# Rescheduled expert-weight loading and hi/lo splitting across the SP, Pool, ACT, DVE and PE streams, with a reordered layer-norm and h-split and extra PE warm-up

A Trainium2 kernel in raw Bass, reviewed for correctness before it was run.

## The reference

~~~python
import numpy as np
import jax
import jax.numpy as jnp
def _softmax(x, axis=-1):
    return jax.nn.softmax(x, axis=axis)
def _gelu(x):
    return jax.nn.gelu(x, approximate=True)
def _silu(x):
    return jax.nn.silu(x)
def _sigmoid(x):
    return jax.nn.sigmoid(x)
def _layernorm(x, axis=-1, eps=1e-05):
    m = jnp.mean(x, axis=axis, keepdims=True)
    v = jnp.var(x, axis=axis, keepdims=True)
    return (x - m) / jnp.sqrt(v + eps)
def _scatter_add(tgt, idx, src, axis=0):
    return tgt.at[idx].add(src)
def _segment_sum(src, seg, n):
    return jax.ops.segment_sum(src, seg, n)
kernel_name = 'mk_cond_seq_d1_seqx_r4_e78fef'
def setup_inputs(seed: int=0):
    np.random.seed(seed)
    _w = jnp.asarray
    def _rec_inputs():
        import jax
        import jax.numpy as jnp
        _rk = jax.random.key(seed)
        x = -0.0002928 + 1 * jax.random.normal(jax.random.fold_in(_rk, 1), (32, 64, 256), jnp.float32)
        _lenS = 64 - jax.random.randint(jax.random.fold_in(_rk, 7), (32,), 0, max(1, 64 // 4) + 1, jnp.int32)
        _lenS2 = 64 - jax.random.randint(jax.random.fold_in(_rk, 8), (32,), 0, max(1, 64 // 4) + 1, jnp.int32)
        itok_B_0_7 = jax.random.randint(jax.random.fold_in(_rk, 11), (32,), 0, 8, jnp.int32)
        return (x, itok_B_0_7)
    x, itok_B_0_7 = _rec_inputs()
    def _L0_cond_setup():
        import jax, jax.numpy as jnp
        import numpy as np
        E, H, I = (8, 256, 1024)
        B, S = (4, 256)
        LN_EPS = 1e-12
        key = jax.random.key(seed)
        ks = jax.random.split(key, 8)
        x = jax.random.normal(ks[0], (B, S, H), dtype=jnp.float32)
        expert_idx = jax.random.randint(ks[1], (B,), 0, E, dtype=jnp.int64)
        Wi = jax.random.normal(ks[2], (E, H, I), dtype=jnp.float32) * 0.02
        bi = jnp.zeros((E, I), dtype=jnp.float32)
        Wo = jax.random.normal(ks[3], (E, I, H), dtype=jnp.float32) * 0.02
        bo = jnp.zeros((E, H), dtype=jnp.float32)
        gamma = jnp.ones((E, H), dtype=jnp.float32)
        beta = jnp.zeros((E, H), dtype=jnp.float32)
        return {'input_tensor': x, 'expert_idx': expert_idx, 'Wi': Wi, 'bi': bi, 'Wo': Wo, 'bo': bo, 'gamma': gamma, 'beta': beta}
    _L0_cond_all = _L0_cond_setup()
    _L0_cond_in = {k: v for k, v in _L0_cond_all.items() if k in ('Wi', 'bi', 'Wo', 'bo', 'gamma', 'beta')}
    del _L0_cond_all
    return {'x': x, 'itok_B_0_7': itok_B_0_7, 'L0_cond_Wi': _L0_cond_in['Wi'], 'L0_cond_bi': _L0_cond_in['bi'], 'L0_cond_Wo': _L0_cond_in['Wo'], 'L0_cond_bo': _L0_cond_in['bo'], 'L0_cond_gamma': _L0_cond_in['gamma'], 'L0_cond_beta': _L0_cond_in['beta']}
def reference(x, itok_B_0_7, L0_cond_Wi, L0_cond_bi, L0_cond_Wo, L0_cond_bo, L0_cond_gamma, L0_cond_beta):
    import jax
    import jax.numpy as jnp
    def _L0_cond_ref(input_tensor, expert_idx, Wi, bi, Wo, bo, gamma, beta):
        import jax, jax.numpy as jnp
        import numpy as np
        E, H, I = (8, 256, 1024)
        B, S = (4, 256)
        LN_EPS = 1e-12
        Wi_b = Wi[expert_idx]
        bi_b = bi[expert_idx]
        Wo_b = Wo[expert_idx]
        bo_b = bo[expert_idx]
        g_b = gamma[expert_idx]
        be_b = beta[expert_idx]
        h = jax.nn.gelu(jnp.einsum('bsh,bhi->bsi', input_tensor, Wi_b) + bi_b[:, None, :], approximate=False)
        o = jnp.einsum('bsi,bih->bsh', h, Wo_b) + bo_b[:, None, :]
        r = o + input_tensor
        mu = jnp.mean(r, axis=-1, keepdims=True)
        var = jnp.mean(jnp.square(r - mu), axis=-1, keepdims=True)
        y = (r - mu) * jax.lax.rsqrt(var + LN_EPS)
        return y * g_b[:, None, :] + be_b[:, None, :]
    x = _L0_cond_ref(x, itok_B_0_7, L0_cond_Wi, L0_cond_bi, L0_cond_Wo, L0_cond_bo, L0_cond_gamma, L0_cond_beta)
    return x
_drawn_inputs = setup_inputs
def setup_inputs(seed=0):
    import zlib
    import numpy as np
    out = dict(_drawn_inputs(seed))
    spreads = {'L0_cond_bi': (0.0, 0.1),
     'L0_cond_bo': (0.0, 0.1),
     'L0_cond_gamma': (1.0, 0.2),
     'L0_cond_beta': (0.0, 0.1)}
    factors = {}
    for name, (base, spread) in spreads.items():
        noise = np.random.default_rng([zlib.crc32(name.encode()), seed]).standard_normal(out[name].shape)
        drawn = base * np.exp(spread * noise) if base else spread * noise
        out[name] = jnp.asarray(drawn.astype(out[name].dtype))
    for name, factor in factors.items():
        out[name] = (out[name] * factor).astype(out[name].dtype)
    return out
~~~

## The kernel before

This version passed the check below.

~~~python
from contextlib import ExitStack
import concourse.bass as bass
from concourse import mybir
FP32 = mybir.dt.float32
FP32R = mybir.dt.float32r
I32 = mybir.dt.int32
ALU = mybir.AluOpType
ACT = mybir.ActivationFunctionType
P = 128
LN_EPS = 1e-12
def expert_ffn(nc, x, idx, Wi, bi, Wo, bo, gamma, beta, out):
    B, S, H = x.shape
    E, _, I = Wi.shape
    TILE = P // S
    QUAD = 2 * TILE
    N = QUAD * S
    HC, IC = H // P, I // P
    MAX_BLOCKS = (B + (QUAD - 1) * E) // QUAD
    BLOCKS = MAX_BLOCKS + 1
    STORE_LAG = 4
    WARM_UP = 12
    PIECES = 4
    PER = 2 * IC // PIECES
    LN_STEPS = 4
    assert TILE == 2
    T_BEGIN, T_END, T_WORD = 0, E, 2 * E
    SECOND = B
    THERE = (B * B, 2 * B * B)
    EXPERT = 4 * B * B
    T_ALL = T_WORD + 2 * BLOCKS
    ctx = ExitStack()
    with ctx:
        def sb(name, shape, dt=FP32):
            return ctx.enter_context(nc.sbuf_tensor(name, shape, dt))
        def pb(name, shape, dt=FP32):
            return ctx.enter_context(nc.psum_tensor(name, shape, dt))
        def sem(name):
            return ctx.enter_context(nc.semaphore(name))
        wi_in = sb("wi_in", [P, 2, HC, I])
        wi_hi = sb("wi_hi", [P, 2, HC, I], FP32R)
        wi_lo = sb("wi_lo", [P, 2, HC, I], FP32R)
        wo_in = sb("wo_in", [P, 2, IC, H])
        wo_hi = sb("wo_hi", [P, 2, IC, H], FP32R)
        wo_lo = sb("wo_lo", [P, 2, IC, H], FP32R)
        x_in = sb("x_in", [P, 2, 2, H])
        xs = sb("xs", [P, BLOCKS + 1, 2, H])
        xT_hi = sb("xT_hi", [P, HC, N], FP32R)
        xT_lo = sb("xT_lo", [P, HC, N], FP32R)
        h = sb("h", [P, IC, N])
        h_hi = sb("h_hi", [P, IC, N], FP32R)
        h_lo = sb("h_lo", [P, IC, N], FP32R)
        biT = sb("biT", [P, E * IC])
        bi_rows = sb("bi_rows", [E * IC, P])
        bo_bc = sb("bo_bc", [P, E, H])
        gamma_bc = sb("gamma_bc", [P, E, H])
        beta_bc = sb("beta_bc", [P, E, H])
        ident = sb("ident", [P, P])
        r = sb("r", [P, H])
        centred = sb("centred", [P, H])
        stats = sb("stats", [P, 6])
        meanvar = sb("meanvar", [P, 2])
        var_eps = sb("var_eps", [P, 1])
        minus_half = sb("minus_half", [P, 1])
        rstd = sb("rstd", [P, 1])
        scratch = sb("scratch", [P, 1])
        idx_i = sb("idx_i", [B, 1], I32)
        idx_f = sb("idx_f", [B, 1])
        expert_iota = sb("expert_iota", [B, E])
        slot_iota = sb("slot_iota", [B, 2 * TILE * BLOCKS])
        sample_iota = sb("sample_iota", [B, 1])
        before = sb("before", [B, B])
        ones = sb("ones", [B, B])
        onehot = sb("onehot", [B, E])
        padded_i = sb("padded_i", [B, E], I32)
        blocks_i = sb("blocks_i", [B, E], I32)
        nblocks = sb("nblocks", [B, E])
        ends = sb("ends", [B, 2 * E])
        place = sb("place", [B, E])
        placed = sb("placed", [B, E])
        slot_of = sb("slot_of", [B, 1])
        code = sb("code", [B, TILE])
        flagged = sb("flagged", [B, 1])
        perm = sb("perm", [B, 2 * TILE * BLOCKS])
        table = sb("table", [1, T_ALL], I32)
        preact = pb("preact", [P, IC // 2, 512])
        sums_ps = pb("sums_ps", [P, 2, 512])
        xT_ps = pb("xT_ps", [P, 512])
        tab_ps = pb("tab_ps", [P, 512])
        def xs_rows(n, tile):
            return xs[:, bass.ds(n, 1), tile, :].rearrange("p o h -> p (o h)")
        def sums(tile):
            return sums_ps[:, tile, 0:H]
        def preact_chunk(c):
            return preact[:, c // 2, (c % 2) * N:(c % 2 + 1) * N]
        def piece(part, i):
            tile, half = i // 2, i % 2
            return part[:, half * PER:(half + 1) * PER, tile * P:(tile + 1) * P]
        idx_loaded = sem("idx_loaded")
        bi_loaded = sem("bi_loaded")
        bo_loaded = sem("bo_loaded")
        rows_loaded = [sem(f"rows_loaded{e}") for e in range(0, E, 2)]
        wi_loaded = [sem(f"wi_loaded{e}") for e in range(E)]
        wo_loaded = [sem(f"wo_loaded{s}") for s in range(2)]
        wi_hi_done = sem("wi_hi_done")
        wi_lo_done = sem("wi_lo_done")
        wo_hi_done = sem("wo_hi_done")
        wo_lo_done = sem("wo_lo_done")
        first_x_loaded = sem("first_x_loaded")
        x_loaded = sem("x_loaded")
        const_step = sem("const_step")
        sort_step = sem("sort_step")
        ranked = sem("ranked")
        permuted = sem("permuted")
        table_ready = sem("table_ready")
        biT_ps_ready = sem("biT_ps_ready")
        biT_ready = sem("biT_ready")
        xT_ps_ready = sem("xT_ps_ready")
        xT_hi_done = sem("xT_hi_done")
        xT_ready = sem("xT_ready")
        preact_ready = sem("preact_ready")
        gelu_done = sem("gelu_done")
        h_hi_done = sem("h_hi_done")
        h_lo_done = sem("h_lo_done")
        h_used = sem("h_used")
        x_biased = sem("x_biased")
        sums_free = sem("sums_free")
        ln_step = sem("ln_step")
        var_ready = sem("var_ready")
        rstd_ready = sem("rstd_ready")
        y_ready = sem("y_ready")
        stored = sem("stored")
        block = ctx.enter_context(nc.Block())
        def load_wi(eng, e):
            if e >= 2:
                eng.wait_ge(wi_lo_done, e - 1)
            eng.dma_start(wi_in[:, e % 2, :, :], Wi[e, :, :].rearrange("(k p) n -> p k n", p=P)).then_inc(wi_loaded[e], 16)
        def load_wo(eng, e):
            if e >= 2:
                eng.wait_ge(wo_lo_done, e - 1)
            eng.dma_start(wo_in[:, e % 2, :, :], Wo[e, :, :].rearrange("(c p) n -> p c n", p=P)).then_inc(wo_loaded[e % 2], 16)
        def load_rows(eng, dst, src, e0, e1, done):
            eng.dma_start(dst[:, e0:e1, :].rearrange("p e h -> p (e h)"),
                          src[e0:e1, :].rearrange("e h -> (e h)").partition_broadcast(P)).then_inc(done, 16)
        def load_gamma_beta(eng, e):
            load_rows(eng, gamma_bc, gamma, e, e + 2, rows_loaded[e // 2])
            load_rows(eng, beta_bc, beta, e, e + 2, rows_loaded[e // 2])
        def is_first(t):
            return isinstance(t, int) and t == 0
        def x_tile(t, tile):
            return x_in[:, 1 if is_first(t) else 0, tile, :]
        def load_block(eng, t, tiles=(0, 1)):
            if not isinstance(t, int):
                eng.wait_ge(x_biased, t * 2)
                eng.wait_ge(xT_ps_ready, t)
            for tile in tiles:
                w = word(eng, t, tile)
                for half in range(TILE):
                    eng.dma_start(x_tile(t, tile)[half * S:(half + 1) * S, :],
                                  x[bass.ds(sample(w, half), 1), :, :].rearrange("o s h -> (o s) h")).then_inc(
                                      first_x_loaded if is_first(t) else x_loaded, 16)
        def store_half(eng, n, tile, half, b):
            eng.dma_start(out[bass.ds(b, 1), :, :].rearrange("o s h -> (o s) h"),
                          xs_rows(n, tile)[half * S:(half + 1) * S, :]).then_inc(stored, 16)
        def entry(eng, at, hi, lo=0):
            return eng.value_load(table[0:1, bass.ds(at, 1)], min_val=lo, max_val=hi)
        def all_blocks(eng):
            return entry(eng, T_END + E - 1, MAX_BLOCKS, B // QUAD)
        def word(eng, t, tile, back=0):
            return entry(eng, t * 2 + (T_WORD + tile - 2 * back), E * EXPERT - 1)
        def sample(w, half):
            return w // SECOND % B if half else w % B
        def expert(eng, w):
            return eng.snap(w // EXPERT)
        def store_tile(eng, n, tile, w):
            for half in range(TILE):
                with eng.If(w // THERE[half] % 2 > 0):
                    store_half(eng, n, tile, half, sample(w, half))
                with eng.Else():
                    eng.nop()
        def store_block(eng, t):
            words = [word(eng, t, tile, STORE_LAG) for tile in range(2)]
            eng.wait_ge(y_ready, t * 2)
            for tile in range(2):
                store_tile(eng, t - (STORE_LAG - 1), tile, words[tile])
        @block.sync
        def _(sp):
            sp.dma_start(idx_i[:, :], idx.rearrange("(b o) -> b o", o=1)).then_inc(idx_loaded, 16)
            sp.dma_start(bi_rows[:, :], bi.rearrange("e (c p) -> (e c) p", p=P)).then_inc(bi_loaded, 16)
            sp.wait_ge(table_ready, 1)
            load_block(sp, 0, [0])
            load_block(sp, 1, [0])
            load_wi(sp, 1)
            load_rows(sp, bo_bc, bo, 0, E, bo_loaded)
            load_gamma_beta(sp, 0)
            load_wo(sp, 1)
            blocks = all_blocks(sp)
            begin = 0
            for e in range(E):
                end = entry(sp, T_END + e, MAX_BLOCKS)
                stop = sp.snap(end + (end < blocks) + 1).with_bounds(min_val=1, max_val=MAX_BLOCKS + 1)
                first = 2
                if e > 0:
                    first = sp.snap(begin + sum((begin < n) for n in range(1, 3)))
                with sp.If(first < stop):
                    with sp.Fori(first, stop) as t:
                        with sp.If(t > STORE_LAG - 1):
                            store_block(sp, t.with_bounds(min_val=STORE_LAG, max_val=MAX_BLOCKS))
                        with sp.Else():
                            sp.nop()
                        load_block(sp, t)
                    sp.nop()
                with sp.Else():
                    sp.nop()
                begin = stop
                if e + 2 < E:
                    load_wi(sp, e + 2)
                    load_wo(sp, e + 2)
            for more in range(1, STORE_LAG - 1):
                store_block(sp, blocks + more)
            w = word(sp, blocks, 0, 1)
            sp.wait_ge(y_ready, blocks * 2 + (2 * STORE_LAG - 3))
            store_tile(sp, blocks, 0, w)
            sp.wait_ge(stored, 16 * B)
        @block.gpsimd
        def _(pool):
            nc.gpsimd.iota(expert_iota[:, :], [[1, E]], base=0, channel_multiplier=0,
                           allow_small_or_imprecise_dtypes=True).then_inc(const_step, 1)
            nc.gpsimd.iota(slot_iota[:, :], [[1, 2 * TILE * BLOCKS]], base=0, channel_multiplier=0,
                           allow_small_or_imprecise_dtypes=True).then_inc(const_step, 1)
            nc.gpsimd.iota(sample_iota[:, :], [[0, 1]], base=0, channel_multiplier=1,
                           allow_small_or_imprecise_dtypes=True).then_inc(const_step, 1)
            nc.gpsimd.memset(ones[:, :], 1.0).then_inc(const_step, 1)
            nc.gpsimd.memset(ident[:, :], 0.0).then_inc(const_step, 1)
            nc.gpsimd.memset(minus_half[:, :], -0.5).then_inc(const_step, 1)
            pool.wait_ge(const_step, 6)
            nc.gpsimd.affine_select(out=before[:, :], in_=ones[:, :], compare_op=ALU.is_gt, fill=0.0, base=0,
                                    pattern=[[1, B]], channel_multiplier=-1).then_inc(const_step, 1)
            nc.gpsimd.affine_select(out=ident[:, :], in_=ident[:, :], compare_op=ALU.not_equal, fill=1.0, base=0,
                                    pattern=[[-1, P]], channel_multiplier=1).then_inc(const_step, 1)
            pool.wait_ge(table_ready, 1)
            def split_wo(e):
                pool.wait_ge(wo_hi_done, e + 1)
                nc.gpsimd.tensor_tensor(wo_lo[:, e % 2, :, :], wo_in[:, e % 2, :, :],
                                        wo_hi[:, e % 2, :, :].bitcast(FP32), ALU.subtract).then_inc(wo_lo_done, 1)
            def add_bo(t):
                e = expert(pool, word(pool, t, 0))
                if is_first(t):
                    pool.wait_ge(first_x_loaded, 16 * QUAD)
                else:
                    pool.wait_ge(x_loaded, t * (16 * QUAD))
                for tile in range(2):
                    nc.gpsimd.tensor_tensor(xs_rows(t + 1, tile), x_tile(t, tile),
                                            bo_bc[:, bass.ds(e, 1), :].rearrange("p o h -> p (o h)"),
                                            ALU.add).then_inc(x_biased, 1)
            def roots(n):
                for tile in range(2):
                    pool.wait_ge(var_ready, n * 2 + tile)
                    nc.gpsimd.tensor_tensor(rstd[:, :], var_eps[:, :], minus_half[:, :],
                                            ALU.pow).then_inc(rstd_ready, 1)
            blocks = all_blocks(pool)
            ends_of = [entry(pool, T_END + e, MAX_BLOCKS) for e in range(E)]
            split_wo(0)
            pool.wait_ge(bo_loaded, 16)
            add_bo(0)
            add_bo(1)
            for e in range(E):
                begin = ends_of[e - 1] if e else 0
                if e > 0:
                    split_wo(e)
                with pool.If(begin < ends_of[e]):
                    with pool.Fori(begin, ends_of[e]) as j:
                        with pool.If(j > 0):
                            add_bo(j + 1)
                            roots(j)
                        with pool.Else():
                            pool.nop()
                    pool.nop()
                with pool.Else():
                    pool.nop()
            roots(blocks)
        @block.scalar
        def _(act):
            load_wi(act, 0)
            load_wo(act, 0)
            act.sem_inc(gelu_done, IC)
            act.sem_inc(h_used, 2 * IC)
            act.sem_inc(preact_ready, IC)
            act.sem_inc(var_ready, 1)
            act.sem_inc(rstd_ready, 1)
            act.sem_inc(h_hi_done, PIECES)
            act.sem_inc(h_lo_done, PIECES)
            act.sem_inc(y_ready, 2 * STORE_LAG - 2)
            act.wait_ge(const_step, 8)
            nc.scalar.activation(scratch[:, :], minus_half[:, :], ACT.Gelu)
            act.wait_ge(table_ready, 1)
            load_block(act, 0, [1])
            def split_wi(e):
                act.wait_ge(wi_loaded[e], 16)
                if e >= 2:
                    act.wait_ge(preact_ready, ends_of[e - 2] * IC + IC)
                nc.scalar.activation(wi_hi[:, e % 2, :, :], wi_in[:, e % 2, :, :], ACT.Copy).then_inc(wi_hi_done, 1)
            def split_wo(e):
                act.wait_ge(wo_loaded[e % 2], 16 * (e // 2 + 1))
                if e >= 2:
                    act.wait_ge(h_used, ends_of[e - 2] * (2 * IC) + 2 * IC)
                nc.scalar.activation(wo_hi[:, e % 2, :, :], wo_in[:, e % 2, :, :], ACT.Copy).then_inc(wo_hi_done, 1)
            def gelu_block(j):
                e = expert(act, word(act, j, 0))
                for c in range(IC):
                    if c % 2 == 0:
                        act.wait_ge(preact_ready, j * IC + (IC + c + 2))
                    if c % PER == 0:
                        act.wait_ge(h_lo_done, j * PIECES + (PIECES // 2 + c // PER + 1))
                    nc.scalar.activation(h[:, c, :], preact_chunk(c), ACT.Gelu,
                                         bias=biT[:, bass.ds(e * IC + c, 1)]).then_inc(gelu_done, 1)
                for i in range(PIECES):
                    act.wait_ge(gelu_done, j * IC + (IC + (i % 2 + 1) * PER))
                    act.wait_ge(h_used, j * (2 * IC) + (i + 1) * PER)
                    nc.scalar.activation(piece(h_hi, i), piece(h, i), ACT.Copy).then_inc(h_hi_done, 1)
            split_wi(0)
            load_block(act, 1, [1])
            split_wo(0)
            act.wait_ge(biT_ready, 1)
            ends_of = []
            for e in range(E):
                begin = ends_of[e - 1] if e else 0
                ends_of.append(entry(act, T_END + e, MAX_BLOCKS))
                if e > 0:
                    split_wo(e)
                if e + 1 < E:
                    split_wi(e + 1)
                with act.If(begin < ends_of[e]):
                    with act.Fori(begin, ends_of[e]) as j:
                        gelu_block(j)
                    act.nop()
                with act.Else():
                    act.nop()
                if e % 2 == 0 and e + 2 < E:
                    load_gamma_beta(act, e + 2)
            blocks = all_blocks(act)
            w = word(act, blocks, 1, 1)
            act.wait_ge(y_ready, blocks * 2 + (2 * STORE_LAG - 2))
            store_tile(act, blocks, 1, w)
        @block.vector
        def _(dve):
            steps = [0]
            def chain(ins):
                steps[0] += 1
                ins.then_inc(sort_step, 1)
                dve.wait_ge(sort_step, steps[0])
            dve.wait_ge(idx_loaded, 16)
            dve.wait_ge(const_step, 8)
            chain(nc.vector.tensor_copy(idx_f[:, :], idx_i[:, :]))
            chain(nc.vector.tensor_scalar(onehot[:, :], expert_iota[:, :], idx_f[:, 0:1], None, ALU.is_equal))
            chain(nc.vector.tensor_scalar(flagged[:, :], sample_iota[:, :], float(THERE[0]), None, ALU.add))
            chain(nc.vector.scalar_tensor_tensor(code[:, 0:1], idx_f[:, :], float(EXPERT), flagged[:, :],
                                                 ALU.mult, ALU.add))
            chain(nc.vector.tensor_scalar(code[:, 1:2], sample_iota[:, :], float(SECOND), float(THERE[1]),
                                          ALU.mult, ALU.add))
            dve.wait_ge(ranked, 1)
            chain(nc.vector.tensor_scalar(padded_i[:, :], tab_ps[0:B, E:2 * E], float(QUAD - 1), None, ALU.add))
            chain(nc.vector.tensor_scalar(blocks_i[:, :], padded_i[:, :], QUAD.bit_length() - 1, None, ALU.logical_shift_right))
            chain(nc.vector.tensor_copy(nblocks[:, :], blocks_i[:, :]))
            chain(nc.vector.tensor_tensor_scan(ends[:, E:2 * E], ones[:, 0:E], nblocks[:, :], 0.0, ALU.mult, ALU.add))
            chain(nc.vector.tensor_tensor(ends[:, 0:E], ends[:, E:2 * E], nblocks[:, :], ALU.subtract))
            chain(nc.vector.scalar_tensor_tensor(place[:, :], ends[:, 0:E], float(QUAD), tab_ps[0:B, 0:E],
                                                 ALU.mult, ALU.add))
            chain(nc.vector.scalar_tensor_tensor(placed[:, :], place[:, :], 1.0, onehot[:, :],
                                                 ALU.mult, ALU.mult, accum_out=slot_of[:, :]))
            chain(nc.vector.tensor_scalar(perm[:, :], slot_iota[:, :], slot_of[:, 0:1], None, ALU.is_equal))
            chain(nc.vector.tensor_copy(table[0:1, T_BEGIN:T_WORD], ends[0:1, :]))
            dve.wait_ge(permuted, 1)
            nc.vector.tensor_copy(table[0:1, T_WORD:T_ALL], tab_ps[0:1, 2 * E:2 * E + 2 * BLOCKS]).then_inc(table_ready, 1)
            dve.wait_ge(table_ready, 1)
            dve.wait_ge(biT_ps_ready, 1)
            nc.vector.tensor_copy(biT[:, :], tab_ps[:, 256:256 + E * IC]).then_inc(biT_ready, 1)
            def split_xT(t):
                dve.wait_ge(xT_ps_ready, t + 1)
                transposed = xT_ps[:, 0:HC * N].rearrange("p (k n) -> p k n", k=HC)
                nc.vector.tensor_copy(xT_hi[:, :, :], transposed).then_inc(xT_hi_done, 1)
                dve.wait_ge(xT_hi_done, t + 1)
                nc.vector.tensor_tensor(xT_lo[:, :, :], transposed, xT_hi[:, :, :].bitcast(FP32),
                                        ALU.subtract).then_inc(xT_ready, 1)
            def layer_norm(n, tile, e):
                q = n * 2 + tile
                dve.wait_ge(x_biased, n * 2)
                dve.wait_ge(h_used, q * IC + IC)
                row = xs_rows(n, tile)
                nc.vector.tensor_tensor(r[:, :], sums(tile), row, ALU.add).then_inc(sums_free, 1)
                dve.wait_ge(sums_free, q + 2)
                nc.vector.bn_stats(stats[:, :], r[:, :]).then_inc(ln_step, 1)
                dve.wait_ge(ln_step, q * LN_STEPS + 1)
                dve.sem_inc(ln_step, 1)
                nc.vector.bn_aggr(meanvar[:, :], stats[:, :]).then_inc(ln_step, 1)
                dve.wait_ge(ln_step, q * LN_STEPS + 3)
                nc.vector.tensor_scalar(var_eps[:, :], meanvar[:, 1:2], LN_EPS, None, ALU.add).then_inc(var_ready, 1)
                nc.vector.scalar_tensor_tensor(centred[:, :], r[:, :], meanvar[:, 0:1],
                                               gamma_bc[:, bass.ds(e, 1), :].rearrange("p o h -> p (o h)"),
                                               ALU.subtract, ALU.mult).then_inc(ln_step, 1)
                dve.wait_ge(ln_step, q * LN_STEPS + 4)
                dve.wait_ge(rstd_ready, q)
                nc.vector.scalar_tensor_tensor(row, centred[:, :], rstd[:, 0:1],
                                               beta_bc[:, bass.ds(e, 1), :].rearrange("p o h -> p (o h)"),
                                               ALU.mult, ALU.add).then_inc(y_ready, 1)
            blocks = all_blocks(dve)
            very_last_expert = expert(dve, word(dve, blocks, 0, 1))
            ends_of = [entry(dve, T_END + e, MAX_BLOCKS) for e in range(E // 2)]
            dve.sem_inc(sums_free, 3)
            dve.sem_inc(ln_step, 2 * LN_STEPS)
            def split_wi(e):
                dve.wait_ge(wi_hi_done, e + 1)
                nc.vector.tensor_tensor(wi_lo[:, e % 2, :, :], wi_in[:, e % 2, :, :],
                                        wi_hi[:, e % 2, :, :].bitcast(FP32), ALU.subtract).then_inc(wi_lo_done, 1)
            def split_h(j, pieces):
                for i in pieces:
                    dve.wait_ge(h_hi_done, j * PIECES + (PIECES + i + 1))
                    nc.vector.tensor_tensor(piece(h_lo, i), piece(h, i), piece(h_hi, i).bitcast(FP32),
                                            ALU.subtract).then_inc(h_lo_done, 1)
            split_wi(0)
            split_xT(0)
            ends_of += [entry(dve, T_END + e, MAX_BLOCKS) for e in range(E // 2, E)]
            for e in range(E):
                begin, end = ends_of[e - 1] if e else 0, ends_of[e]
                if e + 1 < E:
                    split_wi(e + 1)
                if e % 2 == 0:
                    dve.wait_ge(rows_loaded[e // 2], 16 * 2)
                with dve.If(begin < end):
                    with dve.Fori(begin, end) as j:
                        last_expert = expert(dve, word(dve, j, 0, 1))
                        split_xT(j + 1)
                        split_h(j, (0, 1))
                        with dve.If(j > 0):
                            layer_norm(j, 0, last_expert)
                        with dve.Else():
                            dve.nop()
                        split_h(j, (2, 3))
                        with dve.If(j > 0):
                            layer_norm(j, 1, last_expert)
                        with dve.Else():
                            dve.nop()
                    dve.nop()
                with dve.Else():
                    dve.nop()
            for tile in range(2):
                layer_norm(blocks, tile, very_last_expert)
        @block.tensor
        def _(pe):
            pe.wait_ge(const_step, 8)
            pe.wait_ge(sort_step, 2)
            nc.tensor.matmul(tab_ps[0:B, 0:E], before[:, :], onehot[:, :], start=True, stop=True)
            nc.tensor.matmul(tab_ps[0:B, E:2 * E], ones[:, :], onehot[:, :], start=True, stop=True).then_inc(ranked, 1)
            pe.wait_ge(sort_step, 13)
            for half in range(TILE):
                last = nc.tensor.matmul(tab_ps[0:1, 2 * E:2 * E + 2 * BLOCKS], code[:, half:half + 1],
                                        perm[:, :].rearrange("b (t s) -> b s t", s=TILE)[:, half, :],
                                        start=(half == 0), stop=(half == TILE - 1))
            last.then_inc(permuted, 1)
            pe.wait_ge(bi_loaded, 16)
            pe.wait_ge(table_ready, 1)
            nc.tensor.transpose(tab_ps[:, 256:256 + E * IC], bi_rows[:, :],
                                ident[0:E * IC, 0:E * IC]).then_inc(biT_ps_ready, 1)
            for _ in range(WARM_UP):
                nc.tensor.matmul(preact[:, 0, 0:P], ident[:, :], ident[:, :], start=True, stop=True)
            def transpose_x(t):
                if is_first(t):
                    pe.wait_ge(first_x_loaded, 16 * QUAD)
                else:
                    pe.wait_ge(x_loaded, t * (16 * QUAD))
                    pe.wait_ge(xT_ready, t)
                for k in range(HC):
                    for tile in range(2):
                        at = k * N + tile * P
                        last = nc.tensor.transpose(xT_ps[:, at:at + P], x_tile(t, tile)[:, k * P:(k + 1) * P],
                                                   ident[:, :])
                last.then_inc(xT_ps_ready, 1)
            def first_product(j, e):
                pe.wait_ge(xT_ready, j + 1)
                for c in range(IC):
                    if c % 2 == 0:
                        pe.wait_ge(gelu_done, j * IC + (c + 2))
                    for k in range(HC):
                        for w, xT in ((wi_hi, xT_hi), (wi_hi, xT_lo), (wi_lo, xT_hi)):
                            last = nc.tensor.matmul(preact_chunk(c), w[:, e % 2, k, c * P:(c + 1) * P], xT[:, k, :],
                                                    start=(k == 0 and w is wi_hi and xT is xT_hi),
                                                    stop=(k == HC - 1 and w is wi_lo))
                    last.then_inc(preact_ready, 1)
            def second_product(n, e):
                pe.wait_ge(wo_lo_done, e + 1)
                for i in range(PIECES):
                    tile, half = i // 2, i % 2
                    chunks = range(half * PER, (half + 1) * PER)
                    if half == 0:
                        pe.wait_ge(sums_free, n * 2 + tile)
                    pe.wait_ge(h_hi_done, n * PIECES + (i + 1))
                    for c in chunks:
                        for w in (wo_hi, wo_lo):
                            nc.tensor.matmul(sums(tile), h_hi[:, c, tile * P:(tile + 1) * P], w[:, e % 2, c, :],
                                             start=(c == 0 and w is wo_hi), stop=False)
                    pe.wait_ge(h_lo_done, n * PIECES + (i + 1))
                    for c in chunks:
                        nc.tensor.matmul(sums(tile), h_lo[:, c, tile * P:(tile + 1) * P], wo_hi[:, e % 2, c, :],
                                         start=False, stop=(c == IC - 1)).then_inc(h_used, 1)
            transpose_x(0)
            last_begin, begin, end = 0, 0, entry(pe, T_END, MAX_BLOCKS)
            def second_product_of_last_expert(n, e):
                if e > 0:
                    with pe.If(last_begin < begin):
                        second_product(n, e - 1)
                    with pe.Else():
                        pe.nop()
            for e in range(E):
                if e > 0:
                    last_begin, begin, end = begin, end, entry(pe, T_END + e, MAX_BLOCKS)
                with pe.If(begin < end):
                    pe.wait_ge(wi_lo_done, e + 1)
                    with pe.Fori(begin, end) as j:
                        first_product(j, e)
                        transpose_x(j + 1)
                        with pe.If(j > begin):
                            second_product(j, e)
                        with pe.Else():
                            second_product_of_last_expert(j, e)
                            pe.nop()
                    pe.nop()
                with pe.Else():
                    second_product_of_last_expert(begin, e)
                    pe.nop()
            last_begin, begin = begin, end
            second_product_of_last_expert(begin, E)
INPUTS = ["x", "itok_B_0_7", "L0_cond_Wi", "L0_cond_bi", "L0_cond_Wo", "L0_cond_bo", "L0_cond_gamma", "L0_cond_beta"]
def kernel(**inputs):
    import numpy as np
    import concourse.bacc as bacc
    from concourse.bass_utils import run_bass_kernel_spmd
    nc = bacc.Bacc("TRN2", target_bir_lowering=False, num_devices=1)
    arrays, args = {}, []
    for name in INPUTS:
        a = np.ascontiguousarray(inputs[name])
        arrays[name + "_dram"] = a
        args.append(nc.dram_tensor(name + "_dram", a.shape, mybir.dt.from_np(a.dtype), kind="ExternalInput").ap())
    y = nc.dram_tensor("y_dram", inputs["x"].shape, FP32, kind="ExternalOutput").ap()
    expert_ffn(nc, *args, y)
    result = run_bass_kernel_spmd(nc, [arrays], core_ids=[0])
    return result.results[0]["y_dram"]
~~~

## The change

The change takes the splitting of the next expert's weights off the critical path at expert boundaries. `Wi` is fetched three experts ahead and `Wo` one ahead, and each split runs inside the first trip of an expert, behind work that is already waiting. At start-up DVE makes the first `wi_hi` copy itself, leaving ACT free for `wo_hi` of expert 0 and `wi_hi` of expert 1. Six further PE matmuls keep the array warm before the first product.

~~~diff
--- before.py
+++ after.py
@@ -187,13 +187,13 @@
             sp.dma_start(idx_i[:, :], idx.rearrange("(b o) -> b o", o=1)).then_inc(idx_loaded, 16)
             sp.dma_start(bi_rows[:, :], bi.rearrange("e (c p) -> (e c) p", p=P)).then_inc(bi_loaded, 16)
             sp.wait_ge(table_ready, 1)
             load_block(sp, 0, [0])
+            load_wi(sp, 1)
             load_block(sp, 1, [0])
-            load_wi(sp, 1)
             load_rows(sp, bo_bc, bo, 0, E, bo_loaded)
             load_gamma_beta(sp, 0)
-            load_wo(sp, 1)
+            load_wi(sp, 2)
             blocks = all_blocks(sp)
             begin = 0
             for e in range(E):
                 end = entry(sp, T_END + e, MAX_BLOCKS)
@@ -211,11 +211,12 @@
                     sp.nop()
                 with sp.Else():
                     sp.nop()
                 begin = stop
-                if e + 2 < E:
-                    load_wi(sp, e + 2)
-                    load_wo(sp, e + 2)
+                if e + 1 < E:
+                    load_wo(sp, e + 1)
+                if e + 3 < E:
+                    load_wi(sp, e + 3)
             for more in range(1, STORE_LAG - 1):
                 store_block(sp, blocks + more)
             w = word(sp, blocks, 0, 1)
             sp.wait_ge(y_ready, blocks * 2 + (2 * STORE_LAG - 3))
@@ -251,34 +252,42 @@
                 for tile in range(2):
                     nc.gpsimd.tensor_tensor(xs_rows(t + 1, tile), x_tile(t, tile),
                                             bo_bc[:, bass.ds(e, 1), :].rearrange("p o h -> p (o h)"),
                                             ALU.add).then_inc(x_biased, 1)
-            def roots(n):
-                for tile in range(2):
-                    pool.wait_ge(var_ready, n * 2 + tile)
-                    nc.gpsimd.tensor_tensor(rstd[:, :], var_eps[:, :], minus_half[:, :],
-                                            ALU.pow).then_inc(rstd_ready, 1)
+            def root(n, tile):
+                pool.wait_ge(var_ready, n * 2 + tile)
+                nc.gpsimd.tensor_tensor(rstd[:, :], var_eps[:, :], minus_half[:, :], ALU.pow).then_inc(rstd_ready, 1)
             blocks = all_blocks(pool)
             ends_of = [entry(pool, T_END + e, MAX_BLOCKS) for e in range(E)]
             split_wo(0)
             pool.wait_ge(bo_loaded, 16)
             add_bo(0)
             add_bo(1)
             for e in range(E):
                 begin = ends_of[e - 1] if e else 0
-                if e > 0:
-                    split_wo(e)
                 with pool.If(begin < ends_of[e]):
                     with pool.Fori(begin, ends_of[e]) as j:
                         with pool.If(j > 0):
                             add_bo(j + 1)
-                            roots(j)
+                            root(j, 0)
+                        with pool.Else():
+                            pool.nop()
+                        if e > 0:
+                            with pool.If(j > begin):
+                                pool.nop()
+                            with pool.Else():
+                                split_wo(e)
+                        with pool.If(j > 0):
+                            root(j, 1)
                         with pool.Else():
                             pool.nop()
                     pool.nop()
                 with pool.Else():
+                    if e > 0:
+                        split_wo(e)
                     pool.nop()
-            roots(blocks)
+            for tile in range(2):
+                root(blocks, tile)
         @block.scalar
         def _(act):
             load_wi(act, 0)
             load_wo(act, 0)
@@ -312,29 +321,38 @@
                     if c % PER == 0:
                         act.wait_ge(h_lo_done, j * PIECES + (PIECES // 2 + c // PER + 1))
                     nc.scalar.activation(h[:, c, :], preact_chunk(c), ACT.Gelu,
                                          bias=biT[:, bass.ds(e * IC + c, 1)]).then_inc(gelu_done, 1)
+            def split_h(j):
                 for i in range(PIECES):
                     act.wait_ge(gelu_done, j * IC + (IC + (i % 2 + 1) * PER))
                     act.wait_ge(h_used, j * (2 * IC) + (i + 1) * PER)
                     nc.scalar.activation(piece(h_hi, i), piece(h, i), ACT.Copy).then_inc(h_hi_done, 1)
-            split_wi(0)
             load_block(act, 1, [1])
             split_wo(0)
+            split_wi(1)
+            def split_weights(e):
+                if e + 1 < E:
+                    split_wi(e + 1)
+                split_wo(e)
             act.wait_ge(biT_ready, 1)
             ends_of = []
             for e in range(E):
                 begin = ends_of[e - 1] if e else 0
                 ends_of.append(entry(act, T_END + e, MAX_BLOCKS))
-                if e > 0:
-                    split_wo(e)
-                if e + 1 < E:
-                    split_wi(e + 1)
                 with act.If(begin < ends_of[e]):
                     with act.Fori(begin, ends_of[e]) as j:
                         gelu_block(j)
+                        if e > 0:
+                            with act.If(j > begin):
+                                act.nop()
+                            with act.Else():
+                                split_weights(e)
+                        split_h(j)
                     act.nop()
                 with act.Else():
+                    if e > 0:
+                        split_weights(e)
                     act.nop()
                 if e % 2 == 0 and e + 2 < E:
                     load_gamma_beta(act, e + 2)
             blocks = all_blocks(act)
@@ -401,8 +419,10 @@
                 dve.wait_ge(rstd_ready, q)
                 nc.vector.scalar_tensor_tensor(row, centred[:, :], rstd[:, 0:1],
                                                beta_bc[:, bass.ds(e, 1), :].rearrange("p o h -> p (o h)"),
                                                ALU.mult, ALU.add).then_inc(y_ready, 1)
+            dve.wait_ge(wi_loaded[0], 16)
+            nc.vector.tensor_copy(wi_hi[:, 0, :, :], wi_in[:, 0, :, :]).then_inc(wi_hi_done, 1)
             blocks = all_blocks(dve)
             very_last_expert = expert(dve, word(dve, blocks, 0, 1))
             ends_of = [entry(dve, T_END + e, MAX_BLOCKS) for e in range(E // 2)]
             dve.sem_inc(sums_free, 3)
@@ -417,31 +437,36 @@
                     nc.vector.tensor_tensor(piece(h_lo, i), piece(h, i), piece(h_hi, i).bitcast(FP32),
                                             ALU.subtract).then_inc(h_lo_done, 1)
             split_wi(0)
             split_xT(0)
+            split_wi(1)
             ends_of += [entry(dve, T_END + e, MAX_BLOCKS) for e in range(E // 2, E)]
             for e in range(E):
                 begin, end = ends_of[e - 1] if e else 0, ends_of[e]
-                if e + 1 < E:
-                    split_wi(e + 1)
                 if e % 2 == 0:
                     dve.wait_ge(rows_loaded[e // 2], 16 * 2)
                 with dve.If(begin < end):
                     with dve.Fori(begin, end) as j:
                         last_expert = expert(dve, word(dve, j, 0, 1))
                         split_xT(j + 1)
-                        split_h(j, (0, 1))
+                        if 0 < e < E - 1:
+                            with dve.If(j > begin):
+                                dve.nop()
+                            with dve.Else():
+                                split_wi(e + 1)
                         with dve.If(j > 0):
                             layer_norm(j, 0, last_expert)
                         with dve.Else():
                             dve.nop()
-                        split_h(j, (2, 3))
+                        split_h(j, range(PIECES))
                         with dve.If(j > 0):
                             layer_norm(j, 1, last_expert)
                         with dve.Else():
                             dve.nop()
                     dve.nop()
                 with dve.Else():
+                    if 0 < e < E - 1:
+                        split_wi(e + 1)
                     dve.nop()
             for tile in range(2):
                 layer_norm(blocks, tile, very_last_expert)
         @block.tensor
@@ -501,8 +526,10 @@
                     for c in chunks:
                         nc.tensor.matmul(sums(tile), h_lo[:, c, tile * P:(tile + 1) * P], wo_hi[:, e % 2, c, :],
                                          start=False, stop=(c == IC - 1)).then_inc(h_used, 1)
             transpose_x(0)
+            for _ in range(WARM_UP // 2):
+                nc.tensor.matmul(preact[:, 0, 0:P], ident[:, :], ident[:, :], start=True, stop=True)
             last_begin, begin, end = 0, 0, entry(pe, T_END, MAX_BLOCKS)
             def second_product_of_last_expert(n, e):
                 if e > 0:
                     with pe.If(last_begin < begin):
~~~

## The check

The check is the build for the chip, then a run in the instruction-level simulator with its race detector on. The run must end, and the outputs must be finite and agree with the reference within bounds. The ways it can end:

A. it passes
B. a data race: two accesses to the same memory (SBUF, PSUM or DRAM) that nothing orders, a PSUM bank conflict among them
C. a semaphore race: a wait that different increments can meet, or an increment or clear that is not ordered with a wait and can change what the wait sees
D. deadlock or hang: instructions wait on each other for ever, whether the build finds the cycle, the simulator stops, or the run times out
E. NaN or inf turns up in an output or on the way
F. wrong values: finite, but they differ from the reference by more than the check allows
G. a read of memory that was never written or still holds another tile's data, or an access out of bounds
H. the build refuses the kernel: no space, an operand or instruction that the hardware rules do not allow, or a check of the builder such as low-precision accumulation
I. the chip stops the program with an error

## The review, before the run

Constants: QUAD=4, IC=8, PIECES=4, PER=4, E=8, MAX_BLOCKS=14.

**Deadlock, engine by engine.**
- SP: after expert e's loop it has loaded x up to block end+1, or up to the dummy block at the end. That needs `add_bo(end)` and `transpose_x(end)`, both done by the end of expert e's trips, and, for the stores between the loads, `y_ready` from earlier trips. `load_wo(e+1)` waits for `wo_lo_done` e. `load_wi(e+3)` waits for `wi_lo_done` e+2, which DVE reaches in its prologue for e=0 and otherwise in expert e's first trip or its Else.
- ACT: `split_weights(e)` comes after `gelu_block(begin)`, which needs `wi_lo_done` e+1 from the previous expert. `wo_loaded` comes from SP's previous step. No cycle.
- Pool: `split_wo(e)` sits between `root(j, 0)` and `root(j, 1)`. PE needs `wo_lo_done` e+1 only from trip begin+1 on, or in the next expert.
- DVE: `split_h(j, range(PIECES))` needs `h_used` up to 16j+16, which is block j-1's second product. For tile 1 that needs `sums_free` 2j+1, released by trip j-1. No dependence on trip j's `layer_norm(j, 1, …)`.
- Empty experts: every Else performs the same splits, so counts reach 8 for `wi_hi_done`, `wi_lo_done`, `wo_hi_done` and `wo_lo_done`.

**Buffer reuse.**
- `wi_in[0]`: `load_wi(sp, 2)` waits for `wi_lo_done` 1.
- `wi_hi[0]`, rewritten by ACT for expert 2: guarded by `preact_ready`. If expert 0 is empty, `wi_loaded[2]` still orders it behind DVE's `split_wi(0)`.
- `wo_hi`/`wo_lo`: guarded by `h_used` at `ends_of[e - 2] * (2 * IC) + 2 * IC`. Safe.
- `h`, `h_hi`, `h_lo`: the `h_lo_done` and `h_used` thresholds still cover the new order.
- `rstd`, `var_eps`, `r`, `centred`: DVE's own waits on `sums_free` and `ln_step` plus `var_ready`/`rstd_ready`. Back-to-back layer norms already existed in the tail.
- `preact[:, 0, 0:P]`: the new warm-up matmuls precede every product on PE, and nothing reads them. Later chunks start with `start=True`.

**Build and numerics.** Tensors and sizes are unchanged. DVE already writes FP32R through `tensor_copy` into `xT_hi`, so the moved copy uses a known form.

**Semaphores with several incrementers.** `x_loaded`, `rows_loaded`, `var_ready`, `rstd_ready`, `y_ready`, `h_used` and `h_lo_done` are each raised from more than one source. Their waits either need everything that can have arrived or are already covered by an earlier increment in program order. `first_x_loaded` is separate from `x_loaded` for the same reason.

**The doubtful place: `wi_hi_done`.** Before, ACT made all eight increments in program order, so a value of e+1 meant that expert e's copy was done. Now there are two producers:
- DVE: `nc.vector.tensor_copy(wi_hi[:, 0, :, :], wi_in[:, 0, :, :]).then_inc(wi_hi_done, 1)`, after `wi_loaded[0]`.
- ACT: the prologue's `split_wi(1)`, after `table_ready`, `wo_loaded[0]` and `wi_loaded[1]`. For e=1 the `preact_ready` wait is skipped.

Nothing in ACT's path waits for DVE's copy. `table_ready` is raised before it, and `biT_ready` is awaited only after `split_wi(1)`. SP's `load_wi(sp, 1)` waits for neither `biT_ready` nor DVE's copy.

DVE's `split_wi(0)` then does `dve.wait_ge(wi_hi_done, e + 1)`, which is ≥ 1. Either increment meets it. If ACT's lands first, DVE may subtract while its own copy of `wi_hi[0]` is still in the pipeline. The Trainium skill's VectorE page says that the DRAIN between DVE instructions does not make a same-engine read-after-write safe, so the wait is needed.

In likely timing DVE wins by microseconds, because ACT must first run `split_wo(0)` and then a 2048-element copy. Values would then be right, but the ordering is luck, and a detector that checks semaphore ordering should object. Later waits (≥ 2 and up) need both producers and are sound. A semaphore of its own for the DVE copy, or an ACT wait on it, would close the gap.

Least trusted: the wait for 1 on `wi_hi_done` in DVE's `split_wi(0)`.

A 17%, B 9%, C 66%, D 4%, E 0.5%, F 1%, G 1%, H 1%, I 0.5%

Forecast: C.

## The result

The version failed with a semaphore race.

~~~text
SemaphoreRace: Activation (I-3335) increments semaphore 117:wi_hi_done from 1 to 2 and is not ordered after DVE (I-4862)'s wait for it >= 1, which can be met by DVE (I-4796) (incremented it to 1) and also by this update: on hardware the wait may pass after either.
~~~

## The repair

A later version passed the same check. Against the failing version:

~~~diff
--- before.py
+++ after.py
@@ -101,6 +101,7 @@
         rows_loaded = [sem(f"rows_loaded{e}") for e in range(0, E, 2)]
         wi_loaded = [sem(f"wi_loaded{e}") for e in range(E)]
         wo_loaded = [sem(f"wo_loaded{s}") for s in range(2)]
+        first_wi_hi_done = sem("first_wi_hi_done")
         wi_hi_done = sem("wi_hi_done")
         wi_lo_done = sem("wi_lo_done")
         wo_hi_done = sem("wo_hi_done")
@@ -421,14 +422,17 @@
                                                beta_bc[:, bass.ds(e, 1), :].rearrange("p o h -> p (o h)"),
                                                ALU.mult, ALU.add).then_inc(y_ready, 1)
             dve.wait_ge(wi_loaded[0], 16)
-            nc.vector.tensor_copy(wi_hi[:, 0, :, :], wi_in[:, 0, :, :]).then_inc(wi_hi_done, 1)
+            nc.vector.tensor_copy(wi_hi[:, 0, :, :], wi_in[:, 0, :, :]).then_inc(first_wi_hi_done, 1)
             blocks = all_blocks(dve)
             very_last_expert = expert(dve, word(dve, blocks, 0, 1))
             ends_of = [entry(dve, T_END + e, MAX_BLOCKS) for e in range(E // 2)]
             dve.sem_inc(sums_free, 3)
             dve.sem_inc(ln_step, 2 * LN_STEPS)
             def split_wi(e):
-                dve.wait_ge(wi_hi_done, e + 1)
+                if e > 0:
+                    dve.wait_ge(wi_hi_done, e)
+                else:
+                    dve.wait_ge(first_wi_hi_done, 1)
                 nc.vector.tensor_tensor(wi_lo[:, e % 2, :, :], wi_in[:, e % 2, :, :],
                                         wi_hi[:, e % 2, :, :].bitcast(FP32), ALU.subtract).then_inc(wi_lo_done, 1)
             def split_h(j, pieces):
~~~

## Which parts matter

Each of these was run through the same check:

- only the part of the repair at lines 104 to 104 (from `wi_hi_done = sem("wi_hi_done")`) of the failing version: failed with a semaphore race, as before
- the repair without its part at lines 424 to 424 (from `nc.vector.tensor_copy(wi_hi[:, 0, :, :], wi_in[:, 0, :, :]).then_inc(w`) of the failing version: deadlocked ("DeadlockException: Deadlock detected! / simulate(): machine quiescent with 9 timeline(s) still parked — deadlock: /   core 0 I-110: parked on SemWait { wait: SyncWait { sync_type: semaphore, id: 119, ant_name: Some("wi_lo_done"), wait_mode: sem_ge_imm, wait_value: Some(1), wait_reg: None }, receive_overhead_ns: 0 }")
- the repair without its part at lines 431 to 431 (from `dve.wait_ge(wi_hi_done, e + 1)`) of the failing version: failed with a data race ("RaceCondition: Single-core race (core 0) / READ(wi_hi) without proper synchronization with prior op WRITE(wi_hi) which is DVE instruction #17, but this READ is only synchronized with DVE instructions through #15. / Prior Instruction I-4796 : DVE TensorCopy wait:S[wi_loaded0]>=16 out=[dt.float32r@wi_hi_set:[[4096, 128], [1, 2048]]] in=[dt.float32@wi_in_set:[[4096, 128], [1, 2048]]]  update:S[first_wi_hi_done]++1")

## Why

The change gave `wi_hi_done` a second producer without giving its first wait a way to tell the two apart.

Before the change, ACT ran `split_wi(0)` to `split_wi(7)` in program order. It made all eight increments of `wi_hi_done`, so a value of 1 could only mean that `wi_hi[:, 0]` had been written.

After the change, the copy for expert 0 is on DVE:

`nc.vector.tensor_copy(wi_hi[:, 0, :, :], wi_in[:, 0, :, :]).then_inc(wi_hi_done, 1)`

ACT still increments the same semaphore, starting with the prologue's `split_wi(1)`. The wait that consumes the first count is `dve.wait_ge(wi_hi_done, e + 1)` in DVE's `split_wi(0)`, which asks for 1.

Nothing on ACT's path to `split_wi(1)` depends on DVE's copy:
- ACT waits for `const_step`, `table_ready`, `wo_loaded[0]` and `wi_loaded[1]`. DVE raises `table_ready` earlier in its stream than the copy.
- `load_wi(sp, 1)` has no `wi_lo_done` wait, because its `if e >= 2` is false.
- The `preact_ready` wait in ACT's `split_wi` is skipped for e = 1 for the same reason.

Either increment can therefore be the one that lifts the semaphore from 0 to 1.

In the failing run DVE's copy (I-4796) came first and ACT raised the value from 1 to 2. The checker objected because ACT's update "is not ordered after DVE (I-4862)'s wait for it >= 1". The order in that run was the intended one, but nothing in the code enforced it.

The repair gives the DVE copy its own semaphore, `first_wi_hi_done`. DVE's `split_wi(0)` waits for that one, and every later split waits for `wi_hi_done` at `e`. ACT is again the only producer of `wi_hi_done`. Its copies for experts 1 to 7 make seven increments, and the waits run from 1 to 7. This is a cure, because each wait now names the write it needs.

The runs of parts show what each line does:
- The declaration alone failed with the same race, since nothing used the new semaphore.
- Without the changed increment, DVE's `split_wi(0)` waits on `first_wi_hi_done`, which nothing raises. Its `wi_lo_done` increment comes after that wait, so a waiter for `wi_lo_done` ≥ 1 parked. Two waits ask for that value, SP's in `load_wi(sp, 2)` and PE's before expert 0's loop. The text does not say which of them is I-110.
- Without the changed wait, the wait for 1 on `wi_hi_done` could be met only by ACT. The checker then reported a data race on `wi_hi` against DVE's TensorCopy. That is the harm the original race allowed: a count from ACT's copy of expert 1 says nothing about expert 0's. By count, the last wait would also have asked for 8 with only 7 increments, a hang that this run did not reach.

The increment and the wait must change together, and both need the declaration.

The rest of the change has no part in the fault: the earlier `Wi` loads, the later `Wo` loads, the splits inside the first trips, the separate `root` calls, the regrouped `split_h` and the extra warm-up. The repair leaves all of it as it was, and the check passed. Moving ACT's `split_wi(1)` ahead of its `biT_ready` wait is not the cause either, by reading. DVE raises `biT_ready` before the new copy, so the old position would not order the two increments (not run).

The evidence does not settle how often ACT's increment would come first on a chip. Nor does it show whether making ACT wait for DVE's copy would also satisfy the checker (not run).

## On a chip

It could do harm on a chip, if ACT's increment arrived while DVE's copy was still in flight: DVE could then compute `wi_lo` of expert 0 from stale `wi_hi`, and the outputs of that expert's samples would be wrong with no error. This rests on the code, and on the Trainium skill's page "VectorE: DVE Perf Modes", which reports measured stale reads between two consecutive DVE instructions with no semaphore. No chip run is shown, and in the simulated run DVE's increment came first.

## The review in hindsight

The review was right, in both the letter and the place. The deciding step was to list who increments `wi_hi_done` before and after the change, and then to ask whether anything on ACT's path waits for DVE's copy. It followed `table_ready`, `wo_loaded[0]`, `wi_loaded[1]` and the skipped `preact_ready` wait, and concluded "Either increment meets it." It did not let the likely timing close the question: "the ordering is luck". The tool message confirms both halves, since DVE was first in the run and the order was still unproven.

One reason is thinner than it should be: "Later waits (≥ 2 and up) need both producers and are sound." ACT alone could reach 2 with `split_wi(1)` and `split_wi(2)`. What prevents that is `load_wi(sp, 2)`, which waits for `wi_lo_done` ≥ 1 and so for DVE's `split_wi(0)`. The conclusion holds, but the line that supports it was not quoted there.

Of its two suggested fixes, the separate semaphore is the one shown to pass. The ACT wait was not run.

## What to carry to other kernels

When work moves from one engine to another and keeps its `then_inc`, list every producer of that semaphore again. A count that meant "this write is done" under one in-order producer loses that meaning once a second, unordered engine can supply it. Check the lowest wait values first, and do not accept an order between two engines that no wait in the code enforces, even when timing makes it likely. When splitting such a semaphore, change the increment, the matching wait and the remaining thresholds together: here one half alone gave a deadlock and the other a data race.
